# A change to a kernel

A Trainium2 kernel in raw Bass. Each change is traced through the code before it is run; then its result is given, and at the end why.

## The inputs

From the reference program:

~~~python
kernel_name = 'mk_seq_postln_d1_jaxref_r8_15bff9'
_drawn_inputs = setup_inputs
def setup_inputs(seed: int=0):
    np.random.seed(seed)
    _w = jnp.asarray
    def _L0_attn_setup():
        import jax, jax.numpy as jnp
        import numpy as np
        B, S, E, H = (2, 256, 128, 16)
        D = E // H
        key = jax.random.key(seed)
        k1, k2, k3 = jax.random.split(key, 3)
        x = jax.random.normal(k1, (B, S, E), dtype=jnp.float32)
        lim_qkv = np.sqrt(6.0 / (E + 3 * E)).astype(np.float32)
        lim_out = np.sqrt(6.0 / (E + E)).astype(np.float32)
        w_qkv = jax.random.uniform(k2, (E, 3 * E), jnp.float32, -lim_qkv, lim_qkv)
        w_out = jax.random.uniform(k3, (E, E), jnp.float32, -lim_out, lim_out)
        return {'x': x, 'w_qkv': w_qkv, 'w_out': w_out}
    _L0_attn_in = _L0_attn_setup()
    def _L0_ffn_setup():
        import jax, jax.numpy as jnp
        import numpy as np
        B, S = (4, 256)
        D_MODEL, D_FF, N_EXPERTS, TOP_K = (128, 512, 8, 2)
        T = B * S
        CAPACITY_FACTOR, MIN_CAP = (1.25, 4)
        CAP = max(int(CAPACITY_FACTOR * (T * TOP_K / N_EXPERTS)), MIN_CAP)
        key = jax.random.key(seed)
        ks = jax.random.split(key, 6)
        def w(k, shape, fan):
            return jax.random.normal(k, shape, jnp.float32) * fan ** (-0.5)
        return {'x': jax.random.normal(ks[0], (B, S, D_MODEL), jnp.float32), 'Wr': w(ks[1], (D_MODEL, N_EXPERTS), D_MODEL), 'W1': w(ks[2], (N_EXPERTS, D_MODEL, D_FF), D_MODEL), 'b1': jnp.zeros((N_EXPERTS, D_FF), jnp.float32), 'W2': w(ks[3], (N_EXPERTS, D_FF, D_MODEL), D_FF), 'b2': jnp.zeros((N_EXPERTS, D_MODEL), jnp.float32), 'fw1': w(ks[4], (D_MODEL, D_FF), D_MODEL), 'fb1': jnp.zeros((D_FF,), jnp.float32), 'fw2': w(ks[5], (D_FF, D_MODEL), D_FF), 'fb2': jnp.zeros((D_MODEL,), jnp.float32)}
    _L0_ffn_in = _L0_ffn_setup()
    _d = {'L0_attn_x': _L0_attn_in['x'], 'L0_attn_w_qkv': _L0_attn_in['w_qkv'], 'L0_attn_w_out': _L0_attn_in['w_out'], 'L0_ffn_Wr': _L0_ffn_in['Wr'], 'L0_ffn_W1': _L0_ffn_in['W1'], 'L0_ffn_b1': _L0_ffn_in['b1'], 'L0_ffn_W2': _L0_ffn_in['W2'], 'L0_ffn_b2': _L0_ffn_in['b2'], 'L0_ffn_fw1': _L0_ffn_in['fw1'], 'L0_ffn_fb1': _L0_ffn_in['fb1'], 'L0_ffn_fw2': _L0_ffn_in['fw2'], 'L0_ffn_fb2': _L0_ffn_in['fb2']}
    _x0 = _d['L0_attn_x']
    _d['L0_attn_x'] = jax.random.normal(jax.random.fold_in(jax.random.key(seed), 1), (16, 512, 128), dtype=_x0.dtype)
    del _x0
    return _d
def setup_inputs(seed=0):
    import zlib
    import numpy as np
    out = dict(_drawn_inputs(seed))
    spreads = {'L0_ffn_b1': (0.0, 0.46),
     'L0_ffn_b2': (0.0, 0.316),
     'L0_ffn_fb1': (0.0, 0.1),
     'L0_ffn_fb2': (0.0, 0.1)}
    factors = {}
    for name, (base, spread) in spreads.items():
        noise = np.random.default_rng([zlib.crc32(name.encode()), seed]).standard_normal(out[name].shape)
        drawn = base * np.exp(spread * noise) if base else spread * noise
        out[name] = jnp.asarray(drawn.astype(out[name].dtype))
    for name, factor in factors.items():
        out[name] = (out[name] * factor).astype(out[name].dtype)
    return out
~~~

## The kernel

This version passes the check below. Parts that the changes do not touch are left out, as marked.

~~~python
from contextlib import ExitStack
import concourse.bass as bass
from concourse import mybir
F32 = mybir.dt.float32
BF16 = mybir.dt.bfloat16
U32 = mybir.dt.uint32
ALU = mybir.AluOpType
ACT = mybir.ActivationFunctionType
AX = mybir.AxisListType
P = 128
BATCH, S, E = 16, 512, 128
H = 16
D = E // H
ST = S // P
SCALE = 1.0 / float(D) ** 0.5
PARTS = 3
QK_ROWS = PARTS * PARTS * D
ROWS = QK_ROWS + PARTS
HALF = H // 2
GROUP = 4
NG = H // GROUP
VW = 32
BANKS = 3
TILES_B = H * ST
ORDER = (((0,), (0,)), ((1,), (1, 2)), ((2, 3), (3,)))
UNITS = NG * ST
EPS = 1e-5
def attention(nc, ctx, block, x_dram, wqkv_dram, wout_dram, ident_dram, z, moments):
    def sb(name, shape, dt):
        return ctx.enter_context(nc.sbuf_tensor(name, shape, dt))
    def ps(name, shape):
        return ctx.enter_context(nc.psum_tensor(name, shape, F32))
    def sem(name):
        return ctx.enter_context(nc.semaphore(name))
    parts_dram = nc.dram_tensor("qk_parts", [2, 2, PARTS, D, H, S], BF16, kind="Internal").ap()
# ... lines 36 to 88 left out
    TASK = {0: "max1", 1: "norm3", 2: "xT", 3: "outT", 4: "proj", 5: "norm0", 6: "q", 7: "k", 8: "v",
            9: "norm1", 10: "max0", 13: "norm2"}
    PRO = 8
    def before_bank(n):
        return n - BANKS + 1 if n >= BANKS else n - (TILES_B - 1) % BANKS if n == 0 else n - BANKS
    def has(task, b):
        if b is None:
            return True
        if task in ("norm3", "outT", "proj"):
            return b > 0
        if task in ("xT", "q", "k"):
            return b < BATCH - 2
        if task in ("max0", "v"):
            return b < BATCH - 1
        return True
    def tasks_before(b, known, u):
        n = sum(1 for v in TASK if v < u and has(TASK[v], known))
        if known is None or known >= 1:
            late = 0
            if known is not None and known == BATCH - 1:
                late = 3
            return 12 * b + 5 - late + n
        return PRO + n
    def batches(engine, body):
        for b in (0, 1):
            body(b, b % 2, b)
        with engine.Fori(1, BATCH // 2 - 1) as i:
            for c in (0, 1):
                body(2 * i + c, c, None)
        for b in (BATCH - 2, BATCH - 1):
            body(b, b % 2, b)
# ... lines 120 to 128 left out
        def parts_to_dram(b, c):
            sp.wait_ge(parts_done, 2 * b + 2)
            for qk in range(2):
                for n in range(PARTS):
                    sp.dma_start(parts_dram[c, qk, n].rearrange("d h s -> h d s"),
                                 part[qk][:, n, :]).then_inc(parts_out, 16)
        def stack_load(b, c, half):
            sp.wait_ge(parts_out, 96 * b + 96)
            hs = slice(half * HALF, (half + 1) * HALF)
            for n in range(PARTS):
                rows = slice(n * PARTS * D, (n + 1) * PARTS * D)
                for r in range(PARTS):
                    sub = slice((n * PARTS + r) * D, (n * PARTS + r + 1) * D)
                    sp.dma_start(q_stack[c][sub, hs, :], parts_dram[c, 0, n, :, hs, :]).then_inc(stack_in[c][half], 16)
                sp.dma_start(k_stack[c][rows, hs, :],
                             parts_dram[c, 1].rearrange("n d h s -> (n d) h s")[:, hs, :]).then_inc(stack_in[c][half], 16)
        def rows(b, c, half):
            sp.wait_ge(mpart3, 2 * b + half + 1)
            for n in range(PARTS):
                sp.dma_start(q_stack[c][QK_ROWS + n:QK_ROWS + n + 1, half * HALF:(half + 1) * HALF, :],
                               max_part[half][:, n, :]).then_inc(mrow_in[half], 16)
# ... lines 150 to 155 left out
        def body(b, c, known):
            rows(b, c, 1)
            if known is None or known < BATCH - 2:
                sp.dma_start(x_stage[c][:, :, :], x_tok[b + 2]).then_inc(load_x[c], 16)
                parts_to_dram(b + 2, c)
                sp.wait_ge(scores_b, TILES_B * b + TILES_B // 2)
                stack_load(b + 2, c, 0)
            if known is None or known < BATCH - 1:
                rows(b + 1, 1 - c, 0)
            if known is None or known < BATCH - 2:
                sp.wait_ge(scores_b, TILES_B * b + TILES_B)
                stack_load(b + 2, c, 1)
        batches(sp, body)
    @block.gpsimd
    def _(pool):
        for n, tile in enumerate([k_stack[0][64:P, :, :], k_stack[1][64:P, :, :],
                                  v_ones[0][:, :, :, :], v_ones[1][:, :, :, :]]):
            nc.gpsimd.memset(tile, 1.0).then_inc(ones_set, 1)
            pool.wait_ge(ones_set, n + 1)
        def split(b, qk):
            n = 2 * b + qk
            pool.wait_ge(part2_done, n + 1)
            nc.gpsimd.tensor_tensor(part[qk][:, 2, :], rest[qk][:, :], part[qk][:, 1, :],
                                    ALU.subtract).then_inc(parts_done, 1)
        for b in (0, 1):
            for qk in (0, 1):
                split(b, qk)
        def body(b, c, known):
            if known is None or known < BATCH - 2:
                for qk in (0, 1):
                    split(b + 2, qk)
# ... lines 187 to 189 left out
        def misc_turn(count):
            pe.wait_ge(misc_rd, count)
        def t_xT(b, c, count):
            if isinstance(b, int):
                pe.wait_ge(load_x[c], 16 * (b // 2) + 16)
            else:
                pe.wait_ge(load_x[c], 8 * (b - c) + 16)
            misc_turn(count)
            for t in range(ST):
                last = nc.tensor.transpose(misc_ps[:, t * P:(t + 1) * P], x_stage[c][:, t, :], ident[:, :])
            last.then_inc(misc_wr, 1)
        def t_qk(b, c, count, qk):
            misc_turn(count)
            nc.tensor.matmul(misc_ps[:, :], w_qkv[:, qk * E:(qk + 1) * E], xT[c][:, :],
                             start=True, stop=True).then_inc(misc_wr, 1)
        def t_v(b, c, count):
            misc_turn(count)
            for t in range(ST):
                last = nc.tensor.matmul(misc_ps[:, t * P:(t + 1) * P], xT[c][:, t * P:(t + 1) * P],
                                        w_qkv[:, 2 * E:3 * E], start=True, stop=True)
            last.then_inc(misc_wr, 1)
        def t_max(b, half, count):
            pe.wait_ge(max_done, 64 * b + 32 * half + 32)
            misc_turn(count)
            nc.tensor.transpose(misc_ps[0:HALF * ST, 0:P], neg_max[half][:, :, :].rearrange("p h t -> p (h t)"),
                                ident[:, :]).then_inc(misc_wr, 1)
        def t_norm(b, g, count):
            pe.wait_ge(raw_done, NG * b + g + 1)
            misc_turn(count)
            for t in range(ST):
                last = nc.tensor.transpose(misc_ps[:, t * P:(t + 1) * P], out_raw[g % 2][:, t * P:(t + 1) * P],
                                           ident[:, :])
            last.then_inc(misc_wr, 1)
        def t_outT(b, c, count):
            misc_turn(count)
            for t in range(ST):
                last = nc.tensor.transpose(misc_ps[:, t * P:(t + 1) * P],
                                           out_tok[c][:, t, :, :].rearrange("p h d -> p (h d)"), ident[:, :])
            last.then_inc(misc_wr, 1)
        def t_proj(b, count):
            misc_turn(count)
            for t in range(ST):
                last = nc.tensor.matmul(misc_ps[:, t * P:(t + 1) * P], outT[:, t * P:(t + 1) * P], w_out[:, :],
                                        start=True, stop=True)
            last.then_inc(misc_wr, 1)
        def score_max(b, c, h, tiles=range(ST)):
            if h % HALF == 0 and 0 in tiles:
                pe.wait_ge(stack_in[c][h // HALF], 96 * (b - c) + 192)
            for t in tiles:
                n = ST * h + t
                if not isinstance(b, int) or b > 0 or n >= BANKS:
                    pe.wait_ge(max_done, TILES_B * b + before_bank(n))
                nc.tensor.matmul(max_ps[:, n % BANKS, :], q_stack[c][0:QK_ROWS, h, t * P:(t + 1) * P],
                                 k_stack[c][0:QK_ROWS, h, :], start=True, stop=True).then_inc(scores_a, 1)
        def score_exp(b, c, u, heads):
            g, t = u // ST, u % ST
            if u % (UNITS // 2) == 0 and 0 in heads:
                pe.wait_ge(mrow_in[u // (UNITS // 2)], 48 * b + 48)
            for j in heads:
                h = g * GROUP + j
                n = GROUP * u + j
                if not isinstance(b, int) or b > 0 or n >= BANKS:
                    pe.wait_ge(exp_done, TILES_B * b + before_bank(n))
                nc.tensor.matmul(exp_ps[:, n % BANKS, :], k_stack[c][0:ROWS, h, t * P:(t + 1) * P],
                                 q_stack[c][0:ROWS, h, :], start=True, stop=True).then_inc(scores_b, 1)
        def pv(b, v_slot, u):
            g, t = u // ST, u % ST
            pe.wait_ge(exp_done, TILES_B * b + GROUP * u + GROUP)
            if t == 0 and (not isinstance(b, int) or (b, g) != (0, 0)):
                pe.wait_ge(raw_done, NG * b + g)
            for j in range(GROUP):
                mm = nc.tensor.matmul(pv_ps[VW * j:VW * (j + 1), :], v_ones[v_slot][:, t, g * GROUP + j, :],
                                      probs[u % 2][:, j, :], start=(t == 0), stop=(t == ST - 1))
            mm.then_inc(pv_done, 1)
# ... lines 264 to 317 left out
        def exps(b, u):
            if not isinstance(b, int) or 16 * b + u >= 2:
                act.wait_ge(pv_done, 16 * b + u - 1)
            for j in range(GROUP):
                n = GROUP * u + j
                act.wait_ge(scores_b, TILES_B * b + n + 1)
                nc.scalar.activation(probs[u % 2][:, j, :], exp_ps[:, n % BANKS, :], ACT.Exp,
                                     scale=SCALE).then_inc(exp_done, 1)
        def e_xT(b, c, count):
            act.wait_ge(misc_wr, count + 1)
            nc.scalar.copy(xT[c][:, :], misc_ps[:, :]).then_inc(misc_rd, 1)
        def e_part1(b, count, qk):
            act.wait_ge(misc_wr, count + 1)
            if not isinstance(b, int) or b >= 1:
                act.wait_ge(parts_out, 96 * b)
            nc.scalar.copy(part[qk][:, 0, :], misc_ps[:, :]).then_inc(part1_done, 1)
        def e_part2(b, count, qk):
            act.wait_ge(misc_rd, count + 1)
            nc.scalar.copy(part[qk][:, 1, :], rest[qk][:, :]).then_inc(part2_done, 1)
        def e_v(b, c, count):
            act.wait_ge(misc_wr, count + 1)
            nc.scalar.copy(v_ones[c][:, :, :, 0:D], misc_ps[:, :].rearrange("p (t h d) -> p t h d", t=ST, h=H)
                           ).then_inc(misc_rd, 1)
        def e_max(b, half, count):
            act.wait_ge(misc_wr, count + 1)
            if not isinstance(b, int) or b >= 1:
                act.wait_ge(mrow_in[half], 48 * b)
            nc.scalar.copy(max_part[half][:, 0, :], misc_ps[0:HALF * ST, 0:P]).then_inc(mpart1, 1)
        def e_outT(b, count):
            act.wait_ge(misc_wr, count + 1)
            nc.scalar.copy(outT[:, :], misc_ps[:, :]).then_inc(misc_rd, 1)
        def e_raw(b, g, count):
            act.wait_ge(pv_done, 16 * b + 4 * g + 4)
            act.wait_ge(misc_wr, count)
            nc.scalar.copy(out_raw[g % 2][:, :], pv_ps[:, :]).then_inc(raw_done, 1)
# ... lines 353 to 394 left out
    def _(dve):
        def maxima(b, h):
            for t in range(ST):
                dve.wait_ge(scores_a, 64 * b + 4 * h + t + 1)
                if h % HALF == 0 and t == 0 and (not isinstance(b, int) or b >= 1):
                    dve.wait_ge(mpart1, 2 * b - 1 + h // HALF)
                nc.vector.tensor_reduce(neg_max[h // HALF][:, h % HALF, t:t + 1], max_ps[:, (ST * h + t) % BANKS, :], AX.X, ALU.max,
                                        negate=True).then_inc(max_done, 1)
        def d_rest1(b, qk):
            n = 2 * b + qk
            dve.wait_ge(part1_done, n + 1)
            if not isinstance(b, int) or b >= 1:
                dve.wait_ge(parts_done, n - 1)
            nc.vector.tensor_tensor(rest[qk][:, :], misc_ps[:, :], part[qk][:, 0, :], ALU.subtract
                                    ).then_inc(misc_rd, 1)
        def d_max(b, half, count):
            n = 2 * b + half
            dve.wait_ge(mpart1, n + 1)
            mp, mr = max_part[half], max_rest[half]
            nc.vector.tensor_tensor(mr[:, 0, :], misc_ps[0:HALF * ST, 0:P], mp[:, 0, :], ALU.subtract).then_inc(misc_rd, 1)
            dve.wait_ge(misc_rd, count + 1)
            nc.vector.tensor_copy(mp[:, 1, :], mr[:, 0, :]).then_inc(mpart2, 1)
            dve.wait_ge(mpart2, n + 1)
            nc.vector.tensor_tensor(mp[:, 2, :], mr[:, 0, :], mp[:, 1, :], ALU.subtract).then_inc(mpart3, 1)
        def d_norm(b, c, g, count):
            n = NG * b + g
            dve.wait_ge(misc_wr, count + 1)
            view = misc_ps[:, :].rearrange("p (t j w) -> p t j w", t=ST, w=VW)
            nc.vector.reciprocal(inv_den[:, :, :], view[:, :, :, D]).then_inc(inv_done, 1)
            dve.wait_ge(inv_done, n + 1)
            nc.vector.tensor_tensor(out_tok[c][:, :, g * GROUP:(g + 1) * GROUP, :], view[:, :, :, 0:D],
                                    inv_den[:, :, :].unsqueeze(3).to_broadcast([P, ST, GROUP, D]), ALU.mult
                                    ).then_inc(misc_rd, 1)
        def d_z(b, count):
# ... lines 429 to 436 left out
            dve.wait_ge(stats_done, b + 1)
            nc.vector.tensor_scalar(zb, z_stage[:, :, :], 1.0, None, ALU.mult).then_inc(z_kept, 1)
            for t in range(ST):
                last = nc.vector.bn_aggr(tile_moments[:, t, :], tile_stats[:, t, :])
            last.then_inc(aggr_done, 1)
            dve.wait_ge(aggr_done, b + 1)
            nc.vector.tensor_tensor(moments[:, bass.ds(b * ST, ST), :], tile_moments[:, :, :], eps_col[:, :, :],
                                    ALU.add).then_inc(moments_kept, 1)
        nc.vector.memset(eps_col[:, :, 0:1], 0.0)
        nc.vector.memset(eps_col[:, :, 1:2], EPS)
# ... lines 447 to 479 left out
TILES = BATCH * S // P
CHUNKS = BATCH
WAYS = 4
GROUPS = CHUNKS // WAYS
TOK = BATCH * S
FF, EXP, CAP = 512, 8, 320
FC = FF // P
ET = -(-CAP // P)
ET_ROWS = [min(P, CAP - t * P) for t in range(ET)]
FULL = CAP // P
SLOT_TILES = EXP * ET
NOWHERE = 4096.0
ONE_HOT = 16
NHOT = 2 * TILES // ONE_HOT
NV = 6
RANK0 = GROUPS
HOT0 = 9
HOT_END = HOT0 + NHOT // 2 + 1
def feed_forward(nc, ctx, block, w, z, moments, out_dram):
    def sb(name, shape, dt=F32):
        return ctx.enter_context(nc.sbuf_tensor(name, shape, dt))
    def ps(name, shape):
        return ctx.enter_context(nc.psum_tensor(name, shape, F32))
    def sem(name):
        return ctx.enter_context(nc.semaphore(name))
    x1_rows = nc.dram_tensor("x1_rows", [TOK, E], F32, kind="Internal").ap()
    sum_rows = nc.dram_tensor("sum_rows", [TOK + ET * P, E], F32, kind="Internal").ap()
# ... lines 507 to 511 left out
    fb2 = sb("fb2_sb", [P, E])
    w1 = sb("w1_sb", [P, EXP, FF])
    w2 = sb("w2_sb", [P, EXP, FC, E])
    b1 = sb("b1_sb", [P, EXP, FC])
    b2 = sb("b2_sb", [P, EXP, E])
# ... lines 517 to 519 left out
    slot_lo = sb("slot_lo", [P, P])
    slot_hi = sb("slot_hi", [P, SLOT_TILES])
    spare = sb("spare", [P, SLOT_TILES])
    upto = sb("upto", [P, P], BF16)
    ones = sb("ones_bf", [P, P], BF16)
    zero = sb("f_zero", [P, E])
    rstd = sb("rstd", [P, TILES])
    std = sb("std", [P, TILES])
    x1T = sb("x1T", [P, CHUNKS, S])
    hidden = [sb(f"hidden{i}", [P, FC, S]) for i in range(2)]
    y_fb = sb("y_fb", [P, TILES, E])
    gathered = sb("gathered", [P, SLOT_TILES, E])
    gatheredT = sb("gatheredT", [P, SLOT_TILES, P])
    logits = sb("logits", [P, TILES, EXP])
    r8 = [sb(f"r8_{i}", [P, TILES, EXP]) for i in range(4)]
    zc, oh1, oh2, slot_of = r8
    cand = logits
    r1 = [sb(f"r1_{i}", [P, TILES]) for i in range(12)]
    m1, e2, s1, s2, sum8, den, free, elig, before, keep, a1, a2 = r1
    zeros = sb("zeros", [P, TILES])
    over = sb("over", [P, TILES])
    elig_b = sb("elig_b", [P, TILES], BF16)
    before_b = sb("before_b", [P, TILES], BF16)
    slot_u = sb("slot_u", [P, TILES], U32)
    part_u = sb("part_u", [P, TILES], U32)
    slot_c = sb("slot_c", [P, TILES])
    hi_c = [sb(f"hi_c{i}", [P, TILES]) for i in range(2)]
    lo_c = [sb(f"lo_c{i}", [P, TILES]) for i in range(2)]
    learn = [sb(f"learn{i}", [P, TILES, NV - 1], BF16) for i in range(2)]
    flat = gathered[:, :, :].rearrange("p t e -> p (t e)").bitcast(BF16)
    one_lo = [flat[:, ONE_HOT * P * i:ONE_HOT * P * (i + 1)].rearrange("p (j s) -> p j s", j=ONE_HOT) for i in range(2)]
    flat = gatheredT[:, :, :].rearrange("p t e -> p (t e)").bitcast(BF16)
    hot_w = ONE_HOT * SLOT_TILES * NV
    one_hi = [flat[:, hot_w * i:hot_w * (i + 1)].rearrange("p (j s v) -> p j s v", j=ONE_HOT, v=NV) for i in range(2)]
    logitT = gathered[:, 0:ST, :].rearrange("p t e -> p (t e)")
    found = sb("found", [P, SLOT_TILES, NV])
    dest = sb("dest", [P, SLOT_TILES])
    slot_w = sb("slot_w", [P, SLOT_TILES])
    tmp_s = sb("tmp_s", [P, SLOT_TILES])
    from_row = sb("from_row", [P, SLOT_TILES], U32)
    to_row = sb("to_row", [P, SLOT_TILES], U32)
    sums, result = z, y_fb
    stats2 = sb("stats2", [P, TILES, 6])
    shift2 = sb("shift2", [P, TILES])
    eps_col = sb("f_eps", [P, 1])
    tr_ps = ps("tr_ps", [P, S])
# ... lines 566 to 589 left out
    y_wr = sem("y_wr")
    y_rd = sem("y_rd")
    fb_done = sem("fb_done")
    elig_done = sem("elig_done")
    rank_wr = sem("rank_wr")
    hot_done = sem("hot_done")
    hot_used = sem("hot_used")
    rows_done = sem("rows_done")
    gather_in = [sem(f"gather_in{e}") for e in range(EXP)]
    zc_done = sem("zc_done")
    logit_e = sem("logit_e")
    sum_ready = sem("sum_ready")
    sum_out = sem("sum_out")
# ... lines 603 to 614 left out
    def by_chunk(rows):
        return rows.rearrange("(c t p) e -> c p t e", p=P, t=ST)
# ... lines 617 to 619 left out
    N_ROUTE, N_FB, N_CONST, N_EXP = 2 * 16, 4 * 16, 6 * 16, 4 * 16
    def chunk_tiles(k):
        return bass.ds(k * ST, ST)
    @block.sync
    def _(sp):
# ... lines 625 to 646 left out
        with sp.Fori(0, CHUNKS) as k:
            sp.wait_ge(sum_ready, k + 1)
            sp.dma_start(sum_view[k], z[:, chunk_tiles(k), :]).then_inc(sum_out, 16)
        sp.wait_ge(scatter_out, 16 * SLOT_TILES)
        for k in range(CHUNKS):
            sp.dma_start(sums[:, chunk_tiles(k), :], sums_view[k]).then_inc(sum_load[k], 16)
# ... lines 653 to 658 left out
    def _(pool):
        nc.gpsimd.memset(w_r[:, :], 0.0).then_inc(consts, 1)
        nc.gpsimd.memset(ones[:, :], 1.0).then_inc(consts, 1)
        nc.gpsimd.memset(zero[:, :], 0.0).then_inc(consts, 1)
        def add_fb2(k):
            pool.wait_ge(y_rd, k + 1)
            yb = y_fb[:, chunk_tiles(k), :]
            nc.gpsimd.tensor_tensor(yb, yb, fb2[:, :].unsqueeze(1).to_broadcast([P, ST, E]), ALU.add
                                    ).then_inc(fb_done, 1)
        def gather(e):
            for t in range(ET):
                n = ET_ROWS[t]
                s = e * ET + t
                pool.indirect_dma_start(out=gathered[0:n, s, :], out_offset=None, in_=x1_rows,
                                        in_offset=bass.IndirectOffsetOnAxis(ap=from_row[0:n, s:s + 1], axis=0)
                                        ).then_inc(gather_in[e], 16)
        def scatter(e):
            pool.wait_ge(weighed, e + 1)
            if e > 0:
                pool.wait_ge(scatter_out, 16 * ET * e)
            for t in range(ET):
                n = ET_ROWS[t]
                s = e * ET + t
                pool.indirect_dma_start(out=sum_rows, out_offset=bass.IndirectOffsetOnAxis(ap=to_row[0:n, s:s + 1], axis=0),
                                        in_=gathered[0:n, s, :], in_offset=None,
                                        compute_op=ALU.add).then_inc(scatter_out, 16)
        pool.wait_ge(ld_fb, N_FB)
        with pool.Fori(0, HOT_END) as k:
            add_fb2(k)
        pool.wait_ge(rows_done, 1)
        pool.wait_ge(x1_out, 16 * CHUNKS)
        for e in range(EXP):
            gather(e)
            if e % 2 == 1 and HOT_END + e // 2 < CHUNKS:
                add_fb2(HOT_END + e // 2)
        pool.wait_ge(sum_out, 16 * CHUNKS)
        pool.wait_ge(spare_out, 16 * ET)
        for e in range(EXP):
            scatter(e)
        for k in range(CHUNKS):
            pool.wait_ge(shift2_done, k + 1)
            tile = k * ST + ST - 1
            nc.gpsimd.tensor_scalar(result[:, tile, :], sums[:, tile, :], rstd[:, tile:tile + 1], shift2[:, tile:tile + 1],
                                    ALU.mult, ALU.add).then_inc(out_ready2, 1)
    @block.tensor
    def _(pe):
        pe.wait_ge(ld_route, N_ROUTE)
        def ranks(e):
            pe.wait_ge(elig_done, e + 1)
            nc.tensor.matmul(rank_ps[:, 0:TILES], upto[:, :], elig_b[:, :], start=True, stop=False)
            nc.tensor.matmul(rank_ps[:, 0:TILES], ones[:, :], before_b[:, :], start=False, stop=True).then_inc(rank_wr, 1)
        def hots(n):
            pe.wait_ge(hot_done, n + 1)
            for j in range(ONE_HOT):
                mm = nc.tensor.matmul(hot_ps, one_lo[n % 2][:, j, :], one_hi[n % 2][:, j, :, :].rearrange("p t v -> p (t v)"),
                                      start=(n == 0 and j == 0), stop=(n == NHOT - 1 and j == ONE_HOT - 1))
            mm.then_inc(hot_used, 1)
        def layer1(k, half):
            for f in range(half * FC // 2, (half + 1) * FC // 2):
                if k > 0:
                    pe.wait_ge(h_rd, FC * (k - 1) + f + 1)
                nc.tensor.matmul(h_ps[:, f, :], fw1[:, f * P:(f + 1) * P], x1T[:, k, :],
                                 start=True, stop=True).then_inc(h_wr, 1)
        def layer2(k, half):
            if half == 0:
                pe.wait_ge(h_rd, FC * k + FC)
                if k > 0:
                    pe.wait_ge(y_rd, k)
            for t in range(half * ST // 2, (half + 1) * ST // 2):
                for f in range(FC):
                    mm = nc.tensor.matmul(y_ps[:, t * P:(t + 1) * P], hidden[k % 2][:, f, t * P:(t + 1) * P], fw2[:, f, :],
                                          start=(f == 0), stop=(f == FC - 1))
            if half == 1:
                mm.then_inc(y_wr, 1)
        def chunk_T(k):
            pe.wait_ge(x1_ready, k + 1)
            if k > 0:
                pe.wait_ge(tr_rd, k)
            for t in range(ST):
                mm = nc.tensor.transpose(tr_ps[:, t * P:(t + 1) * P], z[:, k * ST + t, :], ident[:, :])
            mm.then_inc(tr_wr, 1)
        def router(g):
            pe.wait_ge(tr_rd, g * WAYS + WAYS)
            for j in range(WAYS):
                mm = nc.tensor.matmul(logit_ps[VW * j:VW * (j + 1), :], w_r[:, :], x1T[:, g * WAYS + j, :],
                                      start=True, stop=True)
            mm.then_inc(lt_wr, 1)
        def back(g):
            pe.wait_ge(lt_kept, g + 1)
            if g > 0:
                pe.wait_ge(lg_kept, g)
            for t in range(ST):
                mm = nc.tensor.transpose(rank_ps[:, t * P:(t + 1) * P], logitT[:, t * P:(t + 1) * P], ident[:, :])
            mm.then_inc(lg_wr, 1)
# ... lines 753 to 768 left out
        for half in (0, 1):
            layer1(GROUPS, half)
        back(GROUPS - 1)
        for half in (0, 1):
            layer2(GROUPS - 1, half)
        pe.wait_ge(consts, 2)
        pe.wait_ge(lg_kept, GROUPS)
        for k in range(GROUPS, CHUNKS):
            for half in range(4):
                if half >= 2:
                    layer2(k, half - 2)
                elif k + 1 < CHUNKS:
                    layer1(k + 1, half)
                if half % 2 == 1 and RANK0 <= k < RANK0 + EXP // 2:
                    ranks((k - RANK0) * 2 + half // 2)
                n = 2 * (k - HOT0) + (half - 3) // 2
                if half % 2 == 1 and 0 <= n < NHOT:
                    hots(n)
        def rows_T(e):
            pe.wait_ge(gather_in[e], 16 * ET)
            if e >= 2:
                pe.wait_ge(tr_rd, CHUNKS + e - 1)
            for t in range(ET):
                n = ET_ROWS[t]
                mm = nc.tensor.transpose(tr_b[e % 2][:, t * P:t * P + n], gathered[0:n, e * ET + t, :], ident[0:n, 0:n])
            mm.then_inc(tr_wr, 1)
        def expert2(e):
            pe.wait_ge(h_rd, FC * (CHUNKS + e) + FC)
            if e >= 2:
                pe.wait_ge(weighed, e - 1)
            elif e == 0:
                pe.wait_ge(y_rd, CHUNKS)
            for t in range(ET):
                n = ET_ROWS[t]
                for f in range(FC):
                    mm = nc.tensor.matmul(y_e[e % 2][0:n, t * P:(t + 1) * P], hidden[e % 2][:, f, t * P:t * P + n],
                                          w2[:, e, f, :], start=(f == 0), stop=(f == FC - 1))
            mm.then_inc(y_wr, 1)
# ... lines 807 to 821 left out
    def _(act):
        nc.scalar.activation(std[:, :], moments[:, :, 1], ACT.Sqrt).then_inc(std_done, 1)
        def keep_x1T(k):
            act.wait_ge(tr_wr, k + 1)
            nc.scalar.copy(x1T[:, k, :], tr_ps[:, :]).then_inc(tr_rd, 1)
        def keep_router(g):
            act.wait_ge(lt_wr, g + 1)
            nc.scalar.copy(logitT, logit_ps[:, :]).then_inc(lt_kept, 1)
        def keep_logits(g):
            act.wait_ge(lg_wr, g + 1)
            nc.scalar.copy(logits[:, g * WAYS * ST:(g + 1) * WAYS * ST, :].rearrange("p (j t) e -> p t j e", t=ST),
                           rank_ps[:, :].rearrange("p (t j x) -> p t j x", t=ST, x=VW)[:, :, :, 0:EXP]).then_inc(lg_kept, 1)
        def gelus(k, width, bias, tiles=range(FC)):
            for f in tiles:
                act.wait_ge(h_wr, FC * k + f + 1)
                if f == 0 and k >= 2:
                    act.wait_ge(y_wr, k - 1)
                nc.scalar.activation(hidden[k % 2][:, f, 0:width], h_ps[:, f, 0:width], ACT.Gelu,
                                     bias=bias[:, f:f + 1]).then_inc(h_rd, 1)
        def keep_y(k):
            act.wait_ge(y_wr, k + 1)
            nc.scalar.copy(y_fb[:, chunk_tiles(k), :], y_ps[:, :].rearrange("p (t e) -> p t e", t=ST)
                           ).then_inc(y_rd, 1)
        for g in range(GROUPS):
# ... lines 846 to 857 left out
            keep_router(g)
        gelus(GROUPS, S, fb1)
        keep_logits(GROUPS - 1)
        keep_y(GROUPS - 1)
        for k in range(GROUPS + 1, CHUNKS):
            gelus(k, S, fb1)
            keep_y(k - 1)
            if k == RANK0 + 2:
                act.wait_ge(zc_done, 1)
                nc.scalar.activation(cand[:, :, :], zc[:, :, :], ACT.Exp).then_inc(logit_e, 1)
                nc.scalar.activation(e2[:, :], e2[:, :], ACT.Exp).then_inc(logit_e, 1)
        keep_y(CHUNKS - 1)
        def keep_T(e):
            act.wait_ge(tr_wr, CHUNKS + e + 1)
            nc.scalar.copy(gatheredT[:, e * ET:(e + 1) * ET, :].rearrange("p t e -> p (t e)")[:, 0:CAP],
                           tr_b[e % 2][:, 0:CAP]).then_inc(tr_rd, 1)
        act.wait_ge(ld_exp, N_EXP)
        keep_T(0)
        for e in range(EXP):
            if e + 1 < EXP:
                keep_T(e + 1)
            gelus(CHUNKS + e, CAP, b1[:, e, :])
        def normalise(k):
            act.wait_ge(shift2_done, k + 1)
            for tile in range(k * ST, k * ST + ST - 1):
                last = nc.scalar.activation(result[:, tile, :], sums[:, tile, :], ACT.Identity,
                                            scale=rstd[:, tile:tile + 1], bias=shift2[:, tile:tile + 1])
            last.then_inc(out_ready, 1)
        for k in range(CHUNKS):
            ts = slice(k * ST, (k + 1) * ST)
            act.wait_ge(aggr2_done, k + 1)
            nc.scalar.activation(std[:, ts], moments[:, ts, 1], ACT.Sqrt, bias=eps_col[:, 0:1]).then_inc(std2_done, 1)
            if k > 0:
                normalise(k - 1)
        normalise(CHUNKS - 1)
    @block.vector
    def _(dve):
        done = [0]
        def step(ins):
            done[0] += 1
            ins.then_inc(v, 1)
            dve.wait_ge(v, done[0])
        def each(col, n=EXP):
            return col.unsqueeze(2).to_broadcast([P, TILES, n])
        vec = nc.vector
        dve.wait_ge(std_done, 1)
        step(vec.reciprocal(rstd[:, :], std[:, :]))
        with dve.Fori(0, CHUNKS) as k:
            for t in range(ST):
                tile = bass.ds(k * ST + t, 1)
                row = z[:, tile, :].rearrange("p a e -> p (a e)")
                last = vec.tensor_scalar(row, row, moments[:, tile, 0:1].rearrange("p a e -> p (a e)"), rstd[:, tile],
                                         ALU.subtract, ALU.mult)
            last.then_inc(x1_ready, 1)
        dve.wait_ge(ld_const, N_CONST)
        vec.tensor_copy(upto[:, :], upto_f[:, :])
        for c in (0, 1):
            step(vec.tensor_copy(learn[c][:, :, 0:2], token_f[:, :, :]))
        vec.memset(eps_col[:, :], EPS)
        vec.memset(zeros[:, :], 0.0)
        step(vec.memset(free[:, :], 1.0))
        dve.wait_ge(lg_kept, GROUPS)
        wide = order[:, :].unsqueeze(1).to_broadcast([P, TILES, EXP])
        step(vec.tensor_reduce(m1[:, :], logits[:, :, :], AX.X, ALU.max))
# ... lines 922 to 926 left out
        step(vec.scalar_tensor_tensor(slot_of[:, :, :], oh1[:, :, :], -1000.0, zc[:, :, :], ALU.mult, ALU.add))
        step(vec.tensor_reduce(e2[:, :], slot_of[:, :, :], AX.X, ALU.max))
        step(vec.tensor_tensor(cand[:, :, :], slot_of[:, :, :], each(e2[:, :]), ALU.is_equal))
        step(vec.tensor_tensor(cand[:, :, :], cand[:, :, :], wide, ALU.mult))
        step(vec.tensor_reduce(m1[:, :], cand[:, :, :], AX.X, ALU.max))
        step(vec.tensor_tensor(oh2[:, :, :], cand[:, :, :], each(m1[:, :]), ALU.is_equal))
        dve.sem_inc(zc_done, 1)
        for e in range(EXP):
            step(vec.tensor_tensor(elig[:, :], oh1[:, :, e], oh2[:, :, e], ALU.add))
            step(vec.tensor_tensor(elig[:, :], elig[:, :], free[:, :], ALU.mult))
            vec.tensor_copy(elig_b[:, :], elig[:, :])
            step(vec.tensor_tensor_scan(before[:, :], elig[:, :], zeros[:, :], 0.0, ALU.add, ALU.add))
            vec.tensor_tensor(before_b[:, :], before[:, :], elig[:, :], ALU.subtract).then_inc(elig_done, 1)
            dve.wait_ge(rank_wr, e + 1)
            step(vec.scalar_tensor_tensor(keep[:, :], rank_ps[:, 0:TILES], float(CAP), elig[:, :], ALU.is_le, ALU.mult))
            vec.scalar_tensor_tensor(slot_of[:, :, e], rank_ps[:, 0:TILES], float(e * ET * P), keep[:, :], ALU.add, ALU.mult)
            step(vec.tensor_tensor(elig[:, :], elig[:, :], keep[:, :], ALU.subtract))
            step(vec.tensor_tensor(free[:, :], free[:, :], elig[:, :], ALU.subtract))
        step(vec.tensor_scalar(over[:, :], free[:, :], -1.0, 1.0, ALU.mult, ALU.add))
        dve.wait_ge(logit_e, 2)
        step(vec.tensor_reduce(sum8[:, :], cand[:, :, :], AX.X, ALU.add))
        step(vec.reciprocal(s1[:, :], sum8[:, :]))
        step(vec.tensor_tensor(s2[:, :], s1[:, :], e2[:, :], ALU.mult))
        step(vec.tensor_tensor(den[:, :], s1[:, :], s2[:, :], ALU.add))
        step(vec.tensor_scalar(den[:, :], den[:, :], 1e-9, None, ALU.max))
        step(vec.reciprocal(den[:, :], den[:, :]))
        step(vec.tensor_tensor(den[:, :], den[:, :], free[:, :], ALU.mult))
        for c, (oh, s_) in enumerate(((oh1, s1), (oh2, s2))):
            step(vec.tensor_tensor(s_[:, :], s_[:, :], den[:, :], ALU.mult))
            for i in range(PARTS):
                step(vec.tensor_copy(learn[c][:, :, 2 + i], s_[:, :]))
                if i < PARTS - 1:
                    step(vec.tensor_tensor(s_[:, :], s_[:, :], learn[c][:, :, 2 + i], ALU.subtract))
            step(vec.tensor_tensor(zc[:, :, :], slot_of[:, :, :], oh[:, :, :], ALU.mult))
            step(vec.tensor_reduce(slot_c[:, :], zc[:, :, :], AX.X, ALU.add))
            step(vec.tensor_scalar(elig[:, :], slot_c[:, :], 0.0, None, ALU.is_gt))
            step(vec.scalar_tensor_tensor(elig[:, :], elig[:, :], -NOWHERE - 1.0, slot_c[:, :], ALU.mult, ALU.add))
            step(vec.tensor_scalar(elig[:, :], elig[:, :], NOWHERE, None, ALU.add))
            step(vec.tensor_copy(slot_u[:, :], elig[:, :]))
            step(vec.tensor_scalar(part_u[:, :], slot_u[:, :], P - 1, None, ALU.bitwise_and))
            step(vec.tensor_copy(lo_c[c][:, :], part_u[:, :]))
            step(vec.tensor_scalar(part_u[:, :], slot_u[:, :], P.bit_length() - 1, None, ALU.logical_shift_right))
            step(vec.tensor_copy(hi_c[c][:, :], part_u[:, :]))
        def add_fb(k):
            dve.wait_ge(fb_done, k + 1)
            for t in range(ST):
                tile = z[:, bass.ds(k * ST + t, 1), :].rearrange("p a e -> p (a e)")
                yt = y_fb[:, bass.ds(k * ST + t, 1), :].rearrange("p a e -> p (a e)")
                last = vec.scalar_tensor_tensor(tile, yt, over[:, bass.ds(k * ST + t, 1)], tile, ALU.mult, ALU.add)
            last.then_inc(sum_ready, 1)
        for n in range(NHOT):
            c, t0 = n // (NHOT // 2), n % (NHOT // 2) * ONE_HOT
            ts = slice(t0, t0 + ONE_HOT)
            if n >= 2:
                dve.wait_ge(hot_used, n - 1)
            lo = lo_c[c][:, ts].unsqueeze(2).to_broadcast([P, ONE_HOT, P])
            vec.tensor_tensor(one_lo[n % 2], lo, slot_lo[:, :].unsqueeze(1).to_broadcast([P, ONE_HOT, P]), ALU.is_equal)
            hot = one_hi[n % 2]
            hi = hi_c[c][:, ts].unsqueeze(2).to_broadcast([P, ONE_HOT, SLOT_TILES])
            step(vec.tensor_tensor(hot[:, :, :, 0], hi,
                                   slot_hi[:, :].unsqueeze(1).to_broadcast([P, ONE_HOT, SLOT_TILES]), ALU.is_equal))
            vec.tensor_tensor(hot[:, :, :, 1:NV], hot[:, :, :, 0:1].to_broadcast([P, ONE_HOT, SLOT_TILES, NV - 1]),
                              learn[c][:, ts, :].unsqueeze(2).to_broadcast([P, ONE_HOT, SLOT_TILES, NV - 1]),
                              ALU.mult).then_inc(hot_done, 1)
        dve.wait_ge(hot_used, NHOT)
        step(vec.tensor_copy(found[:, :, :], hot_ps.rearrange("p (t v) -> p t v", v=NV)))
        step(vec.scalar_tensor_tensor(dest[:, :], found[:, :, 1], float(P), found[:, :, 2], ALU.mult, ALU.add))
        vec.tensor_copy(from_row[:, :], dest[:, :])
        step(vec.tensor_tensor(tmp_s[:, :], found[:, :, 0], spare[:, :], ALU.mult))
        step(vec.tensor_tensor(tmp_s[:, :], spare[:, :], tmp_s[:, :], ALU.subtract))
        step(vec.tensor_tensor(tmp_s[:, :], tmp_s[:, :], dest[:, :], ALU.add))
        step(vec.tensor_copy(to_row[:, :], tmp_s[:, :]))
        step(vec.tensor_tensor(slot_w[:, :], found[:, :, 4], found[:, :, 5], ALU.add))
        vec.tensor_tensor(slot_w[:, :], slot_w[:, :], found[:, :, 3], ALU.add).then_inc(rows_done, 1)
        dve.wait_ge(x1_out, 16 * CHUNKS)
        with dve.Fori(0, CHUNKS) as k:
            add_fb(k)
        dve.wait_ge(rows_done, 1)
        dve.wait_ge(ld_exp, N_EXP)
        for e in range(EXP):
            dve.wait_ge(y_wr, CHUNKS + e + 1)
            y = y_e[e % 2][:, :].rearrange("p (t e) -> p t e", e=E)
# ... lines 1009 to 1017 left out
        def invert(k):
            ts = slice(k * ST, (k + 1) * ST)
            dve.wait_ge(std2_done, k + 1)
            vec.reciprocal(rstd[:, ts], std[:, ts]).then_inc(rstd2_done, 1)
        def shift(k):
            ts = slice(k * ST, (k + 1) * ST)
            dve.wait_ge(rstd2_done, k + 1)
            vec.scalar_tensor_tensor(shift2[:, ts], moments[:, ts, 0], -1.0, rstd[:, ts], ALU.mult, ALU.mult
                                     ).then_inc(shift2_done, 1)
# ... lines 1027 to 1041 left out
def program(nc, x, w_qkv, w_out, w, out):
    with nc.sbuf_tensor("z", [P, TILES, E], F32) as z, nc.sbuf_tensor("moments", [P, TILES, 2], F32) as moments:
        with ExitStack() as ctx:
            block = ctx.enter_context(nc.Block())
            nc.disable_value_cache = True
            attention(nc, ctx, block, x, w_qkv, w_out, w["ident"], z, moments)
            nc.disable_value_cache = False
        with ExitStack() as ctx:
            block = ctx.enter_context(nc.Block())
            feed_forward(nc, ctx, block, w, z, moments, out)
_INPUTS = ["L0_attn_x", "L0_attn_w_qkv", "L0_attn_w_out", "L0_ffn_Wr", "L0_ffn_W1", "L0_ffn_W2", "L0_ffn_fw1",
           "L0_ffn_fw2", "L0_ffn_fb2"]
def kernel(**inputs):
# ... lines 1055 to 1063 left out
    arrays["order"] = np.tile(np.arange(EXP, 0, -1, dtype=np.float32), (P, 1))
    arrays["slot_lo"] = np.tile(np.arange(P, dtype=np.float32), (P, 1))
    arrays["slot_hi"] = np.tile(np.arange(SLOT_TILES, dtype=np.float32), (P, 1))
# ... lines 1067 to 1073 left out
    aps = {name: nc.dram_tensor("in_" + name, a.shape, mybir.dt.from_np(a.dtype), kind="ExternalInput").ap()
           for name, a in arrays.items()}
    out = nc.dram_tensor("out_0", (BATCH, S, E), F32, kind="ExternalOutput").ap()
# ... lines 1077 to 1081 left out
~~~

## The check

Each version is built for the chip and then run in the instruction-level simulator with its race detector on. The run must end, and the outputs must be finite and agree with the reference within bounds. A version can fail by a data race, a semaphore race, a deadlock, NaN or inf, wrong values, a read of memory that it has not written, or a refusal by the build. The simulator fills memory that was never written with NaN and refuses most reads of bytes that still belong to an earlier tile.

## Change 1, to the kernel above

~~~diff
--- before.py
+++ after.py
@@ -492,9 +492,9 @@
 ONE_HOT = 16
 NHOT = 2 * TILES // ONE_HOT
 NV = 6
-RANK0 = GROUPS
-HOT0 = 9
-HOT_END = HOT0 + NHOT // 2 + 1
+RANK0 = 4 * GROUPS + 3
+HOT0 = 4 * (GROUPS + 6) + 1
+BIASED = (HOT0 - 1) // 4 - 1
 def feed_forward(nc, ctx, block, w, z, moments, out_dram):
     def sb(name, shape, dt=F32):
         return ctx.enter_context(nc.sbuf_tensor(name, shape, dt))
@@ -534,18 +534,15 @@
     r8 = [sb(f"r8_{i}", [P, TILES, EXP]) for i in range(4)]
     zc, oh1, oh2, slot_of = r8
     cand = logits
-    r1 = [sb(f"r1_{i}", [P, TILES]) for i in range(12)]
-    m1, e2, s1, s2, sum8, den, free, elig, before, keep, a1, a2 = r1
+    m1, e2, sum8, den, free, elig, before, keep = (sb(f"r1_{i}", [P, TILES]) for i in range(8))
     zeros = sb("zeros", [P, TILES])
     over = sb("over", [P, TILES])
     elig_b = sb("elig_b", [P, TILES], BF16)
     before_b = sb("before_b", [P, TILES], BF16)
-    slot_u = sb("slot_u", [P, TILES], U32)
-    part_u = sb("part_u", [P, TILES], U32)
-    slot_c = sb("slot_c", [P, TILES])
-    hi_c = [sb(f"hi_c{i}", [P, TILES]) for i in range(2)]
-    lo_c = [sb(f"lo_c{i}", [P, TILES]) for i in range(2)]
-    learn = [sb(f"learn{i}", [P, TILES, NV - 1], BF16) for i in range(2)]
+    score, slot_c, taken, hi_c, lo_c = (sb(name, [P, 2, TILES]) for name in ("score", "slot_c", "taken", "hi_c", "lo_c"))
+    slot_u, lo_u, hi_u = (sb(name, [P, 2, TILES], U32) for name in ("slot_u", "lo_u", "hi_u"))
+    parts = sb("parts", [P, 2, TILES, NV - 1], BF16)
+    learn = [parts[:, c] for c in range(2)]
     flat = gathered[:, :, :].rearrange("p t e -> p (t e)").bitcast(BF16)
     one_lo = [flat[:, ONE_HOT * P * i:ONE_HOT * P * (i + 1)].rearrange("p (j s) -> p j s", j=ONE_HOT) for i in range(2)]
     flat = gatheredT[:, :, :].rearrange("p t e -> p (t e)").bitcast(BF16)
@@ -593,6 +590,8 @@
     elig_done = sem("elig_done")
     rank_wr = sem("rank_wr")
     hot_done = sem("hot_done")
+    hi_done = sem("hi_done")
+    hot_w_done = sem("hot_w_done")
     hot_used = sem("hot_used")
     rows_done = sem("rows_done")
     gather_in = [sem(f"gather_in{e}") for e in range(EXP)]
@@ -683,14 +682,24 @@
                                         in_=gathered[0:n, s, :], in_offset=None,
                                         compute_op=ALU.add).then_inc(scatter_out, 16)
         pool.wait_ge(ld_fb, N_FB)
-        with pool.Fori(0, HOT_END) as k:
+        with pool.Fori(0, BIASED) as k:
             add_fb2(k)
+        for n in range(NHOT):
+            c, t0 = n // (NHOT // 2), n % (NHOT // 2) * ONE_HOT
+            pool.wait_ge(hi_done, n + 1)
+            hot = one_hi[n % 2]
+            nc.gpsimd.tensor_tensor(hot[:, :, :, 3:NV], hot[:, :, :, 0:1].to_broadcast([P, ONE_HOT, SLOT_TILES, PARTS]),
+                                    learn[c][:, t0:t0 + ONE_HOT, 2:].unsqueeze(2).to_broadcast([P, ONE_HOT, SLOT_TILES, PARTS]),
+                                    ALU.mult).then_inc(hot_w_done, 1)
+            if n % 2 == 1:
+                add_fb2(BIASED + n // 2)
         pool.wait_ge(rows_done, 1)
         pool.wait_ge(x1_out, 16 * CHUNKS)
         for e in range(EXP):
             gather(e)
-            if e % 2 == 1 and HOT_END + e // 2 < CHUNKS:
-                add_fb2(HOT_END + e // 2)
+            k = BIASED + NHOT // 2 + e // 2
+            if e % 2 == 1 and k < CHUNKS:
+                add_fb2(k)
         pool.wait_ge(sum_out, 16 * CHUNKS)
         pool.wait_ge(spare_out, 16 * ET)
         for e in range(EXP):
@@ -709,6 +718,7 @@
             nc.tensor.matmul(rank_ps[:, 0:TILES], ones[:, :], before_b[:, :], start=False, stop=True).then_inc(rank_wr, 1)
         def hots(n):
             pe.wait_ge(hot_done, n + 1)
+            pe.wait_ge(hot_w_done, n + 1)
             for j in range(ONE_HOT):
                 mm = nc.tensor.matmul(hot_ps, one_lo[n % 2][:, j, :], one_hi[n % 2][:, j, :, :].rearrange("p t v -> p (t v)"),
                                       start=(n == 0 and j == 0), stop=(n == NHOT - 1 and j == ONE_HOT - 1))
@@ -779,11 +789,11 @@
                     layer2(k, half - 2)
                 elif k + 1 < CHUNKS:
                     layer1(k + 1, half)
-                if half % 2 == 1 and RANK0 <= k < RANK0 + EXP // 2:
-                    ranks((k - RANK0) * 2 + half // 2)
-                n = 2 * (k - HOT0) + (half - 3) // 2
-                if half % 2 == 1 and 0 <= n < NHOT:
-                    hots(n)
+                at = 4 * k + half
+                if at in range(RANK0, RANK0 + 2 * EXP, 2):
+                    ranks((at - RANK0) // 2)
+                if at in range(HOT0, HOT0 + 2 * NHOT, 2):
+                    hots((at - HOT0) // 2)
         def rows_T(e):
             pe.wait_ge(gather_in[e], 16 * ET)
             if e >= 2:
@@ -862,7 +872,7 @@
         for k in range(GROUPS + 1, CHUNKS):
             gelus(k, S, fb1)
             keep_y(k - 1)
-            if k == RANK0 + 2:
+            if k == RANK0 // 4 + 1:
                 act.wait_ge(zc_done, 1)
                 nc.scalar.activation(cand[:, :, :], zc[:, :, :], ACT.Exp).then_inc(logit_e, 1)
                 nc.scalar.activation(e2[:, :], e2[:, :], ACT.Exp).then_inc(logit_e, 1)
@@ -899,6 +909,8 @@
             dve.wait_ge(v, done[0])
         def each(col, n=EXP):
             return col.unsqueeze(2).to_broadcast([P, TILES, n])
+        def both(col):
+            return col[:, :].unsqueeze(1).to_broadcast([P, 2, TILES])
         vec = nc.vector
         dve.wait_ge(std_done, 1)
         step(vec.reciprocal(rstd[:, :], std[:, :]))
@@ -942,31 +954,34 @@
             vec.scalar_tensor_tensor(slot_of[:, :, e], rank_ps[:, 0:TILES], float(e * ET * P), keep[:, :], ALU.add, ALU.mult)
             step(vec.tensor_tensor(elig[:, :], elig[:, :], keep[:, :], ALU.subtract))
             step(vec.tensor_tensor(free[:, :], free[:, :], elig[:, :], ALU.subtract))
-        step(vec.tensor_scalar(over[:, :], free[:, :], -1.0, 1.0, ALU.mult, ALU.add))
-        dve.wait_ge(logit_e, 2)
-        step(vec.tensor_reduce(sum8[:, :], cand[:, :, :], AX.X, ALU.add))
-        step(vec.reciprocal(s1[:, :], sum8[:, :]))
-        step(vec.tensor_tensor(s2[:, :], s1[:, :], e2[:, :], ALU.mult))
-        step(vec.tensor_tensor(den[:, :], s1[:, :], s2[:, :], ALU.add))
-        step(vec.tensor_scalar(den[:, :], den[:, :], 1e-9, None, ALU.max))
-        step(vec.reciprocal(den[:, :], den[:, :]))
-        step(vec.tensor_tensor(den[:, :], den[:, :], free[:, :], ALU.mult))
-        for c, (oh, s_) in enumerate(((oh1, s1), (oh2, s2))):
-            step(vec.tensor_tensor(s_[:, :], s_[:, :], den[:, :], ALU.mult))
-            for i in range(PARTS):
-                step(vec.tensor_copy(learn[c][:, :, 2 + i], s_[:, :]))
-                if i < PARTS - 1:
-                    step(vec.tensor_tensor(s_[:, :], s_[:, :], learn[c][:, :, 2 + i], ALU.subtract))
-            step(vec.tensor_tensor(zc[:, :, :], slot_of[:, :, :], oh[:, :, :], ALU.mult))
-            step(vec.tensor_reduce(slot_c[:, :], zc[:, :, :], AX.X, ALU.add))
-            step(vec.tensor_scalar(elig[:, :], slot_c[:, :], 0.0, None, ALU.is_gt))
-            step(vec.scalar_tensor_tensor(elig[:, :], elig[:, :], -NOWHERE - 1.0, slot_c[:, :], ALU.mult, ALU.add))
-            step(vec.tensor_scalar(elig[:, :], elig[:, :], NOWHERE, None, ALU.add))
-            step(vec.tensor_copy(slot_u[:, :], elig[:, :]))
-            step(vec.tensor_scalar(part_u[:, :], slot_u[:, :], P - 1, None, ALU.bitwise_and))
-            step(vec.tensor_copy(lo_c[c][:, :], part_u[:, :]))
-            step(vec.tensor_scalar(part_u[:, :], slot_u[:, :], P.bit_length() - 1, None, ALU.logical_shift_right))
-            step(vec.tensor_copy(hi_c[c][:, :], part_u[:, :]))
+            if e == EXP // 2:
+                dve.wait_ge(logit_e, 2)
+                step(vec.tensor_reduce(sum8[:, :], cand[:, :, :], AX.X, ALU.add))
+                step(vec.reciprocal(score[:, 0, :], sum8[:, :]))
+                step(vec.tensor_tensor(score[:, 1, :], score[:, 0, :], e2[:, :], ALU.mult))
+                step(vec.tensor_tensor(den[:, :], score[:, 0, :], score[:, 1, :], ALU.add))
+                step(vec.tensor_scalar(den[:, :], den[:, :], 1e-9, None, ALU.max))
+                step(vec.reciprocal(den[:, :], den[:, :]))
+                step(vec.tensor_tensor(score[:, :, :], score[:, :, :], both(den), ALU.mult))
+        vec.tensor_scalar(over[:, :], free[:, :], -1.0, 1.0, ALU.mult, ALU.add)
+        vec.tensor_tensor(score[:, :, :], score[:, :, :], both(free), ALU.mult)
+        vec.tensor_tensor(zc[:, :, :], slot_of[:, :, :], oh1[:, :, :], ALU.mult)
+        step(vec.tensor_tensor(oh2[:, :, :], slot_of[:, :, :], oh2[:, :, :], ALU.mult))
+        vec.tensor_reduce(slot_c[:, 0, :], zc[:, :, :], AX.X, ALU.add)
+        vec.tensor_reduce(slot_c[:, 1, :], oh2[:, :, :], AX.X, ALU.add)
+        step(vec.tensor_copy(parts[:, :, :, 2], score[:, :, :]))
+        step(vec.tensor_tensor(score[:, :, :], score[:, :, :], parts[:, :, :, 2], ALU.subtract))
+        vec.tensor_scalar(taken[:, :, :], slot_c[:, :, :], 0.0, None, ALU.is_gt)
+        step(vec.tensor_copy(parts[:, :, :, 3], score[:, :, :]))
+        vec.tensor_tensor(score[:, :, :], score[:, :, :], parts[:, :, :, 3], ALU.subtract)
+        step(vec.scalar_tensor_tensor(taken[:, :, :], taken[:, :, :], -NOWHERE - 1.0, slot_c[:, :, :], ALU.mult, ALU.add))
+        vec.tensor_copy(parts[:, :, :, 4], score[:, :, :])
+        step(vec.tensor_scalar(taken[:, :, :], taken[:, :, :], NOWHERE, None, ALU.add))
+        step(vec.tensor_copy(slot_u[:, :, :], taken[:, :, :]))
+        vec.tensor_scalar(lo_u[:, :, :], slot_u[:, :, :], P - 1, None, ALU.bitwise_and)
+        step(vec.tensor_scalar(hi_u[:, :, :], slot_u[:, :, :], P.bit_length() - 1, None, ALU.logical_shift_right))
+        vec.tensor_copy(lo_c[:, :, :], lo_u[:, :, :])
+        step(vec.tensor_copy(hi_c[:, :, :], hi_u[:, :, :]))
         def add_fb(k):
             dve.wait_ge(fb_done, k + 1)
             for t in range(ST):
@@ -979,14 +994,15 @@
             ts = slice(t0, t0 + ONE_HOT)
             if n >= 2:
                 dve.wait_ge(hot_used, n - 1)
-            lo = lo_c[c][:, ts].unsqueeze(2).to_broadcast([P, ONE_HOT, P])
+            lo = lo_c[:, c, ts].unsqueeze(2).to_broadcast([P, ONE_HOT, P])
+            hot = one_hi[n % 2]
+            hi = hi_c[:, c, ts].unsqueeze(2).to_broadcast([P, ONE_HOT, SLOT_TILES])
+            vec.tensor_tensor(hot[:, :, :, 0], hi, slot_hi[:, :].unsqueeze(1).to_broadcast([P, ONE_HOT, SLOT_TILES]),
+                              ALU.is_equal).then_inc(hi_done, 1)
             vec.tensor_tensor(one_lo[n % 2], lo, slot_lo[:, :].unsqueeze(1).to_broadcast([P, ONE_HOT, P]), ALU.is_equal)
-            hot = one_hi[n % 2]
-            hi = hi_c[c][:, ts].unsqueeze(2).to_broadcast([P, ONE_HOT, SLOT_TILES])
-            step(vec.tensor_tensor(hot[:, :, :, 0], hi,
-                                   slot_hi[:, :].unsqueeze(1).to_broadcast([P, ONE_HOT, SLOT_TILES]), ALU.is_equal))
-            vec.tensor_tensor(hot[:, :, :, 1:NV], hot[:, :, :, 0:1].to_broadcast([P, ONE_HOT, SLOT_TILES, NV - 1]),
-                              learn[c][:, ts, :].unsqueeze(2).to_broadcast([P, ONE_HOT, SLOT_TILES, NV - 1]),
+            dve.wait_ge(hi_done, n + 1)
+            vec.tensor_tensor(hot[:, :, :, 1:3], hot[:, :, :, 0:1].to_broadcast([P, ONE_HOT, SLOT_TILES, 2]),
+                              learn[c][:, ts, 0:2].unsqueeze(2).to_broadcast([P, ONE_HOT, SLOT_TILES, 2]),
                               ALU.mult).then_inc(hot_done, 1)
         dve.wait_ge(hot_used, NHOT)
         step(vec.tensor_copy(found[:, :, :], hot_ps.rearrange("p (t v) -> p t v", v=NV)))
~~~

### Trace

1. The diff, hunk by hunk.
   - Constants: GROUPS = 4, so RANK0 = 19, HOT0 = 41, BIASED = 40 // 4 - 1 = 9.
   - SBUF: `s1, s2, a1, a2` and `part_u` go. `score, slot_c, taken, hi_c, lo_c` become [P, 2, 64], with U32 `slot_u, lo_u, hi_u`. `parts` is [P, 2, 64, 5] BF16, with `learn` as views of it.
   - Semaphores `hi_done` and `hot_w_done` are added.
   - Pool: the bias loop is 9 long; eight products write `hot[..., 3:NV]`; the remaining `add_fb2` calls are redistributed.
   - PE: `hots` waits on `hot_w_done` too; ranks and hots are placed by `at = 4 * k + half`.
   - ACT: the two Exp move to k = 19 // 4 + 1 = 5.
   - DVE: the softmax moves into e == 4, the tail is batched over both choices with fewer steps, and the one-hot writes are reordered.

2. Space. The old replaced tensors: 3072 + 512 + 256 + 512 + 512 + 1280 = 6144 bytes per partition. New: 8 * 256 + 5 * 512 + 3 * 512 + 1280 = 7424, a growth of 1280. Of the rest, `z`, `x1T` and `y_fb` take 98304, `w1` and `w2` 32768, `hidden` 16384, `gathered` and `gatheredT` 24576, `logits` and `r8` 10240. With `b2`, `stats2`, the small tiles and the unseen loads (about 6 KiB, `fw1` and `fw2` among them), the sum is near 206600. The Trainium skill gives about 208 KiB usable, 212992, so several KiB remain. The unseen shapes keep this an estimate.

3. Does every chunk get its bias once? The Fori covers 0..8. Odd n = 1, 3, 5, 7 gives 9 + n // 2 = 9, 10, 11, 12. The gathers give k = 13 + e // 2: 13, 14, 15 for e = 1, 3, 5, and 16 is skipped. All 16 are covered, in order, so `fb_done` reaches 16 with its k-th increment meaning chunk k.

4. Are all ranks and hots issued? `at` runs 16..63. Ranks fall on 19, 21, ..., 33, eight of them; hots on 41, ..., 55, eight of them. Ranks begin after `pe.wait_ge(lg_kept, GROUPS)`, so `rank_ps` is free of `back`. All ranks precede all hots, and `start` on the first hot comes long after DVE has read rank 7, since `hot_done` follows that.

5. Can the moved Exp deadlock? ACT at k = 5 first does `gelus(5)` (layer1(5), at 16 and 17) and `keep_y(4)` (`y_wr` 5, from layer2 at 18 and 19, issued before ranks(0)). It then waits `zc_done`, which DVE raises before any rank. DVE waits `logit_e` at e == 4, after ranks(4) at 27. That needs layer1(7) at 24 and 25, whose `h_rd` comes from `gelus(6)`, after the Exp on ACT but not behind DVE's e == 4 wait. No cycle.

6. Can Pool block PE? hots(0) at 41 needs `hot_w_done` 1, after add_fb2(8), `y_rd` 9, from layer2(8) at 34 and 35. Hots(2) at 45 needs Pool past add_fb2(9), layer2(9) at 38 and 39. Hots(4) at 49 needs add_fb2(10), layer2(10) at 42 and 43. Hots(6) at 53 needs add_fb2(11), layer2(11) at 46 and 47. Each producer is issued earlier on PE, and `keep_y` depends only on PE. After hots(7), add_fb2(12) needs layer2(12) at 50 and 51. `add_fb2(13)` between gathers needs layer2(13) at 54 and 55, ahead of `rows_T`. DVE uses `fb_done` only after all hots. Every wait can be met.

7. Is the e == 4 block safe? ACT writes `cand` and `e2`; DVE reads them after `logit_e` 2. No expert step touches `e2`, `cand`, `den`, `score` or `sum8`. Every step there waits on `v`. The later overwrite of `zc` follows the same `logit_e` wait, so ACT's read is over. Multiplying by `free` later is the same 0/1 factor.

8. The tail with fewer steps: is any result read before a wait covers it? VectorE is strict FIFO per the Trainium skill, yet a same-engine read-after-write needs a wait, so each pair counts.
   - `score * free`, `zc` and `over` are unstepped; the `oh2` step covers them before `slot_c` reads `zc` and `oh2`.
   - The two `slot_c` reductions are covered by the `parts 2` step; `taken = slot_c > 0` comes two steps later.
   - `taken` is covered by the `parts 3` step before its scaling.
   - `score - parts 3` is covered by the scaled `taken` step before `parts 4` copies it.
   - `lo_u` is covered by the `hi_u` step; `lo_c`, and earlier `parts 4`, by the final steps.
   No read runs ahead.

9. Values: taken gives -4097 + slot + 4096 = slot - 1, not taken gives 4096, as before. `oh2` is destroyed only after the expert loop, its last reader. `parts` 2, 3, 4 land in hot columns 3, 4, 5 and token columns in 1, 2; `slot_w` sums 3, 4, 5. `learn[c][:, :, 0:2]` is still written from `token_f`.

10. The shared one-hot, n = 0: DVE writes column 0 with `hi_done` 1, then `one_lo`, then waits `hi_done` 1 and writes 1:3 with `hot_done`. Pool waits `hi_done` 1, reads column 0 and `parts`, which completed before the last `step`, and writes 3:6. PE waits both. Is `one_lo` covered by `hot_done`? The later increment on the same FIFO engine covers it, the same form as `last.then_inc(x1_ready, 1)`.
    For n = 2, DVE waits `hot_used` 1, and hots(0) had waited `hot_w_done` 1, so Pool's read of column 0 and its write in that slot are over. For n = 7, `hot_used` 6 does the same for slot 1. Each semaphore has one incrementing engine.

11. Concurrent DVE 1:3 and Pool 3:6 writes interleave within 12-byte groups: bytes 2-5 against 6-11. They share no byte. A detector that compared bounding ranges would object, but the accesses themselves are disjoint. Pool's operands are SBUF with three free dimensions (16, 24, 3), the layout DVE used before; no PSUM.

12. Reuse: `gathered` and `gatheredT` take gather data only after `rows_done`, which follows `hot_used` 8 and so all Pool reads. Lines 922-926 could name a removed tile; they are not shown. `parts[:, c]` indexes two of four dimensions of a tile, and no printed SBUF tile is indexed so.

13. Weighing: no ordering, count or value fault appeared. The riskiest new access is Pool's read of column 0 beside its write of 3:6, closed by `pool.wait_ge(hi_done, n + 1)` forward and `pe.wait_ge(hot_w_done, n + 1)` with `hot_used` backward. Residual risk lies in unseen lines and the detector's granularity. The version is expected to pass.

Verdict before the run: it passes the check (chance of passing: 85 in 100).

### Result

The version passed the check.

## Why change 1 passed

A near version deadlocked:

~~~text
DeadlockException: Deadlock detected!
simulate(): machine quiescent with 22 timeline(s) still parked — deadlock:
  core 0 I-11149: parked on SemWait { wait: SyncWait { sync_type: semaphore, id: 151, ant_name: Some("elig_done"), wait_mode: sem_ge_imm, wait_value: Some(6), wait_reg: None }, receive_overhead_ns: 29 }
  core 0 I-11887: parked on SemWait { wait: SyncWait { sync_type: semaphore, id: 148, ant_name: Some("y_wr"), wait_mode: sem_ge_imm, wait_value: Some(8), wait_reg: None }, receive_overhead_ns: 8 }
[cut]
~~~

From that version to this one:

~~~diff
--- before.py
+++ after.py
@@ -873,5 +873,5 @@
             gelus(k, S, fb1)
             keep_y(k - 1)
-            if k == RANK0 + 2:
+            if k == RANK0 // 4 + 1:
                 act.wait_ge(zc_done, 1)
                 nc.scalar.activation(cand[:, :, :], zc[:, :, :], ACT.Exp).then_inc(logit_e, 1)
~~~

The change moves the softmax into the expert loop, so at `e == EXP // 2` DVE executes `dve.wait_ge(logit_e, 2)` while ranks 5 to 7 are still outstanding. Only ACT's two Exp raise `logit_e`. They sit under `if k == RANK0 // 4 + 1`, and 19 // 4 + 1 = 5 is the first trip of `range(GROUPS + 1, CHUNKS)`. Under that `if` ACT waits only on `zc_done`, which DVE raises before the expert loop, and the waits of `gelus(5)` and `keep_y(4)` ahead of it are met by layer1(5) and layer2(4), issued before ranks(0), so both Exp are issued and no wait closes a cycle.

The near version kept `k == RANK0 + 2`. With RANK0 now counted in quarter-chunks, that is k == 21, and k ends at 15. The Exp are never issued, `logit_e` stays 0, and DVE stops after expert 4, having raised `elig_done` to 5.

The message agrees. I-11149 is parked on `elig_done` >= 6, which is `ranks(5)` at position 29. I-11887 waits for `y_wr` 8, likely ACT's `keep_y(7)`, because layer2(7) sits at 30 and 31 behind the parked rank. ACT had therefore already gone past k = 5, 6 and 7 without an Exp. The two prints do not include DVE's own wait.

The rule comes from the code: a wait needs its increment on a reachable trip. The kernel before the change had RANK0 = GROUPS = 4, so k == 6 was reached.

On a chip. No chip run of this version is shown, and a pass in the simulator leaves that open.

The trace in hindsight. The forecast was right. Step 5 decided it: it placed the Exp at k = 5, its `zc_done` wait ahead of any rank, and DVE's `logit_e` wait at e == 4 with ranks(4) at 27, and found no cycle. Step 2 was an estimate from unseen shapes, and step 12 left lines 922-926 and the form `parts[:, c]` open; the result settles that the build took them. Step 11's doubt about a detector comparing bounding ranges is also settled for this run, as a simulator matter only.

To carry over. When a schedule constant changes its unit, here from chunks to quarter-chunks, recompute every condition that uses it and check that the guarded trip exists in its loop, above all where that trip holds the only increments of a semaphore waited on elsewhere.
